# A change to a kernel

A Trainium2 kernel in raw Bass. Each change is traced through the code before it is run; then its result is given, and at the end why.

## The inputs

The reference program's inputs, by name, type and shape:

~~~text
r_dense_features: float32 [512, 128]
ids: int32 [512, 26]
tbl_0: float32 [1250, 128]
tbl_1: float32 [12500, 128]
tbl_2: float32 [12500, 128]
tbl_3: float32 [1250, 128]
tbl_4: float32 [1250, 128]
tbl_5: float32 [125000, 128]
tbl_6: float32 [12500, 128]
tbl_7: float32 [12500, 128]
tbl_8: float32 [1000, 128]
tbl_9: float32 [12500, 128]
tbl_10: float32 [1250, 128]
tbl_11: float32 [1000, 128]
tbl_12: float32 [1250, 128]
tbl_13: float32 [1250, 128]
tbl_14: float32 [1000, 128]
tbl_15: float32 [1000, 128]
tbl_16: float32 [1000, 128]
tbl_17: float32 [12500, 128]
tbl_18: float32 [1250, 128]
tbl_19: float32 [12500, 128]
tbl_20: float32 [12500, 128]
tbl_21: float32 [1000, 128]
tbl_22: float32 [1000, 128]
tbl_23: float32 [1000, 128]
tbl_24: float32 [1250, 128]
tbl_25: float32 [1000, 128]
W_top1: float32 [607, 512]
b_top1: float32 [512]
W_top2: float32 [512, 256]
b_top2: float32 [256]
W_top3: float32 [256, 1]
~~~

## The kernel

This version passes the check below.

~~~python
from contextlib import ExitStack
import numpy as np
import concourse.bass as bass
from concourse import mybir
P = 128
TABLES = 26
SLOTS = TABLES + 1
SIDE = SLOTS - 1
QUAD = 32
PER_BANK = 4
PARTS = 3
ONE_HOT = [23, 22, 21, 16, 15, 14]
LOOKUP_P = 125
LOOKUP_CHUNKS = 8
BUFFERS = 3
TILE_GROUPS = [(0, 4), (4, 8), (8, 12), (12, 15), (18, 22), (25, 27)]
HALF_GROUPS = [(1, 9), (9, 15), (18, 22), (25, 27)]
GATHERED = [slot for group in HALF_GROUPS for slot in range(*group)]
assert sorted([0] + GATHERED + [f + 1 for f in ONE_HOT]) == list(range(SLOTS))
KEPT = [(0, 4, 4), (4, 8, 8), (8, 12, 12), (12, 16, 16), (16, 20, 20),
        (20, 22, 22), (22, 24, 24), (24, 25, 26), (25, 26, 26)]
KEPT_BY_VECTOR = 5
KEPT_SPLIT = KEPT[KEPT_BY_VECTOR][0]
KEPT_AT = np.cumsum([0] + [(stop - start) * width for start, stop, width in KEPT]).tolist()
PAIR_BLOCKS = KEPT_AT[-1] // P
assert KEPT_AT[-1] == PAIR_BLOCKS * P
F32 = mybir.dt.float32
BF16 = mybir.dt.bfloat16
F16 = mybir.dt.float16
I32 = mybir.dt.int32
ALU = mybir.AluOpType
ACT = mybir.ActivationFunctionType
class Span:
    def __init__(self, tile, half=None):
        self.tile, self.half = tile, half
        self.partitions = slice(0, P) if half is None else slice(half * P // 2, (half + 1) * P // 2)
        self.size = self.partitions.stop - self.partitions.start
        self.samples = slice(tile * P + self.partitions.start, tile * P + self.partitions.stop)
        self.quads = range(self.partitions.start // QUAD, self.partitions.stop // QUAD)
        groups = TILE_GROUPS if half is None else HALF_GROUPS
        self.groups = [(0, 1)] * (half == 0) + groups
def spans_of(batch):
    tiles = batch // P
    return [Span(t) for t in range(tiles - 1)] + [Span(tiles - 1, half) for half in (0, 1)]
WHOLE_LOOKUPS = len(ONE_HOT) - 2
ORDER = """
    busy 50, lookup 0, lookup 1, lookup 2, lookup 3,
    turn 0.0, turn 0.1, lookup 4, turn 0.2, turn 0.3, lookup 5, turn 0.4, turn 0.5, late 4.0, late 4.1,
    gram 0, turn 1.0, turn 1.1, late 4.2, pairs 0, dense 0, layer1 0, turn 1.2, layer2 0,
    turn 1.3, turn 1.4, turn 1.5, layer3 0, late 5.0,
    gram 1, turn 2.0, turn 2.1, late 5.1, pairs 1, dense 1, layer1 1, turn 2.2, layer2 1,
    turn 2.3, turn 2.4, turn 2.5, layer3 1, late 5.2,
    gram 2, turn 3.0, turn 3.1, turn 3.2, pairs 2, dense 2, layer1 2, turn 3.3, layer2 2, turn 3.4, busy 10,
    layer3 2, busy 10,
    gram 3, turn 4.0, turn 4.1, pairs 3, busy 10, turn 4.2, dense 3, busy 8, turn 4.3, busy 6,
    gram 4, busy 30, pairs 4, busy 8, layer1 3, busy 6, layer2 3, layer3 3
"""
def steps_in(order):
    for step in order.split(","):
        what, which = step.split()
        first, _, second = which.partition(".")
        yield what, int(first), int(second or 0)
def gathers_of(spans):
    for u, span in enumerate(spans):
        step = 1 if span.half is None else 2
        for place in range(0, len(GATHERED), step):
            yield u, GATHERED[place:place + step]
def dlrm_tower(nc, dense, ids_and_bases, ids_by_table, constants, tables, lookup_bases, w_pairs, w_dense,
               b1, w2, b2, w3, y):
    batch = dense.shape[0]
    hidden1, hidden2 = w_pairs.shape[2], w2.shape[2]
    TILES = batch // P
    UNITS1 = hidden1 // P
    UNITS2 = hidden2 // P
    H1_HALF = UNITS1 // 2
    SPANS = spans_of(batch)
    STEPS = list(steps_in(ORDER))
    GATHERS = list(gathers_of(SPANS))
    LATE_SAMPLES = slice(batch // 2, batch)
    EARLY_SAMPLES = [slice(0, batch if i < WHOLE_LOOKUPS else LATE_SAMPLES.start) for i in range(len(ONE_HOT))]
    SPANS_TO = [sum(span.tile <= t for span in SPANS) for t in range(TILES)]
    TURN = {(u, g): i for i, (u, g) in enumerate((u, g) for what, u, g in STEPS if what == "turn")}
    with ExitStack() as ctx:
        def sb(name, shape, dt=F32):
            return ctx.enter_context(nc.sbuf_tensor(name, shape, dt))
        def psum(name, shape):
            return ctx.enter_context(nc.psum_tensor(name, shape, F32))
        def sem(name):
            return ctx.enter_context(nc.semaphore(name))
        ids_sb = sb("ids_sb", [P, 2, len(GATHERS)], I32)
        row_at = sb("row_at", [P, len(GATHERS)], I32)
        dense_sb = sb("dense_sb", [P, TILES, P])
        rows = sb("rows", [P, len(GATHERS), P])
        constants_sb = sb("constants_sb", [P, P + LOOKUP_CHUNKS])
        eye = constants_sb[:, 0:P]
        row_numbers = constants_sb[:, P:P + LOOKUP_CHUNKS]
        features = sb("features", [P, batch, SLOTS])
        ids_spread = sb("ids_spread", [P, len(ONE_HOT), batch], I32)
        ids_half = sb("ids_half", [P, 2, batch], F16)
        table_sb = sb("table_sb", [P, 2, LOOKUP_CHUNKS * P])
        table_parts = sb("table_parts", [P, BUFFERS, PARTS, LOOKUP_CHUNKS * P], BF16)
        table_rest = sb("table_rest", [P, LOOKUP_CHUNKS * P])
        chosen = sb("chosen", [P, BUFFERS, LOOKUP_CHUNKS, batch], BF16)
        zeros = sb("zeros", [P, P], BF16)
        products = sb("products", [P, SIDE, QUAD])
        kept = sb("kept", [P, 2, PAIR_BLOCKS * P])
        pairs = sb("pairs", [P, 2, PAIR_BLOCKS, P])
        w_pairs_sb = sb("w_pairs_sb", [P, PAIR_BLOCKS, hidden1])
        w_dense_sb = sb("w_dense_sb", [P, 2, hidden1])
        w_dense_sum = sb("w_dense_sum", [P, hidden1])
        b1_sb = sb("b1_sb", [P, UNITS1])
        w2_sb = sb("w2_sb", [P, UNITS1, hidden2])
        b2_sb = sb("b2_sb", [P, UNITS2])
        w3_sb = sb("w3_sb", [P, UNITS2])
        h1 = sb("h1", [P, UNITS1, P])
        h2 = sb("h2", [P, UNITS2, P])
        y_sb = sb("y_sb", [P, TILES])
        turned_ps = [psum(f"turned_ps{i}", [P, PER_BANK * P]) for i in range(2)]
        gram_ps = psum("gram_ps", [P, 2, QUAD * QUAD // 2])
        gram = gram_ps[:, :, :].rearrange("p b (s m) -> p (b s) m", m=QUAD)
        lookup_ps = [gram_ps[:, i, :] for i in range(2)]
        pairs_ps = psum("pairs_ps", [P, PAIR_BLOCKS, P])
        h1_ps = [psum(f"h1_ps{i}", [P, UNITS1 // 2, P]) for i in range(2)]
        h2_ps = h1_ps[0][:, 0:UNITS2, :]
        y_ps = h1_ps[1][:, 0, 0:1]
        late_bank = psum("late_bank", [P, PER_BANK * P])
        late_ps = late_bank[:, 0:batch - LATE_SAMPLES.start]
        idle_ps = late_bank[:, PER_BANK * P - P:PER_BANK * P]
        ids_in = sem("ids_in")
        constants_in = sem("constants_in")
        dense_in = sem("dense_in")
        w1_in = sem("w1_in")
        w_rest_in = sem("w_rest_in")
        ids_spread_in = [sem(f"ids_spread_in{i}") for i in range(len(ONE_HOT))]
        table_in = [sem(f"table_in{i}") for i in range(2)]
        gathered = [[sem(f"gathered_{u}_{g}") for g in range(len(span.groups))] for u, span in enumerate(SPANS)]
        row_at_done = sem("row_at_done")
        zeros_set = sem("zeros_set")
        ids_halved = sem("ids_halved")
        chosen_done = sem("chosen_done")
        hi_done = sem("hi_done")
        rest_done = sem("rest_done")
        mid_done = sem("mid_done")
        lo_done = sem("lo_done")
        looked_up = sem("looked_up")
        lookup_copied = sem("lookup_copied")
        looked_up_late = sem("looked_up_late")
        late_copied = sem("late_copied")
        w_dense_summed = sem("w_dense_summed")
        turned = sem("turned")
        features_act = sem("features_act")
        features_dve = sem("features_dve")
        gram_done = sem("gram_done")
        products_done = sem("products_done")
        kept_dve = sem("kept_dve")
        kept_act = sem("kept_act")
        pairs_turned = sem("pairs_turned")
        pairs_copied = sem("pairs_copied")
        h1_done = sem("h1_done")
        h1_relu_act = sem("h1_relu_act")
        h1_relu_dve = sem("h1_relu_dve")
        h2_done = sem("h2_done")
        h2_relu = sem("h2_relu")
        y_done = sem("y_done")
        y_copied = sem("y_copied")
        y_out = sem("y_out")
        def load_table(queue, i):
            first = lookup_bases[i]
            by_partition = tables[first:first + LOOKUP_P * LOOKUP_CHUNKS, :].rearrange("(p c) d -> p (c d)", p=LOOKUP_P)
            for lo, hi in ((0, 112), (112, LOOKUP_P)):
                queue.dma_start(table_sb[lo:hi, i % 2, :], by_partition[lo:hi, :]).then_inc(table_in[i % 2], 16)
        def load_ids_spread(queue, i):
            queue.dma_start(ids_spread[:, i, :],
                            ids_by_table[i:i + 1, :].to_broadcast([P, batch])).then_inc(ids_spread_in[i], 16)
        def rows_of(u, slots):
            return len(slots) * SPANS[u].size
        def group_of(u, slot):
            return next(g for g, (first, stop) in enumerate(SPANS[u].groups) if first <= slot < stop)
        def blocks(u, g):
            first, stop = SPANS[u].groups[g]
            dense_block = [dense_sb[:, SPANS[u].tile, :]] if first == 0 else []
            return dense_block + [rows[0:rows_of(v, slots), i, :] for i, (v, slots) in enumerate(GATHERS)
                                  if v == u and first <= slots[0] < stop]
        def copy_of_turned(u, g):
            first, stop = SPANS[u].groups[g]
            if SPANS[u].half == 0 and first == 0:
                samples = slice(SPANS[u].tile * P, (SPANS[u].tile + 1) * P)
            else:
                samples = SPANS[u].samples
            size = samples.stop - samples.start
            here = turned_ps[TURN[u, g] % 2][:, 0:(stop - first) * size]
            return (features[:, samples, first:stop].rearrange("d s f -> d f s"),
                    here.rearrange("d (f s) -> d f s", s=size))
        def kept_run(u, run):
            start, stop, width = KEPT[run]
            out = kept[SPANS[u].partitions, u % 2, KEPT_AT[run]:KEPT_AT[run + 1]]
            return out.rearrange("s (m n) -> s m n", n=width), products[SPANS[u].partitions, start:stop, 0:width]
        def copies(count, parity):
            return (count + 1 - parity) // 2
        block = ctx.enter_context(nc.Block())
        @block.sync
        def _(sp):
            sp.dma_start(ids_sb[:, :, :], ids_and_bases).then_inc(ids_in, 16)
            load_ids_spread(sp, 0)
            sp.dma_start(constants_sb[:, :], constants).then_inc(constants_in, 16)
            load_table(sp, 1)
            load_ids_spread(sp, 1)
            sp.dma_start(dense_sb[:, :, :], dense.rearrange("(t p) d -> p t d", p=P)).then_inc(dense_in, 16)
            for i in range(2, len(ONE_HOT)):
                load_ids_spread(sp, i)
                sp.wait_ge(rest_done, i - 1)
                load_table(sp, i)
            sp.dma_start(w_dense_sb[:, :, :], w_dense).then_inc(w1_in, 16)
            sp.dma_start(w_pairs_sb[:, :, :], w_pairs).then_inc(w1_in, 16)
            sp.dma_start(b1_sb[:, :], b1).then_inc(w_rest_in, 16)
            sp.dma_start(w2_sb[:, :, :], w2).then_inc(w_rest_in, 16)
            sp.dma_start(b2_sb[:, :], b2).then_inc(w_rest_in, 16)
            sp.dma_start(w3_sb[:, :], w3).then_inc(w_rest_in, 16)
            sp.wait_ge(y_copied, TILES)
            sp.dma_start(y, y_sb[:, :]).then_inc(y_out, 16)
            sp.wait_ge(y_out, 16)
        @block.gpsimd
        def _(pool):
            pool.wait_ge(row_at_done, 1)
            for i, (u, slots) in enumerate(GATHERS):
                n = rows_of(u, slots)
                pool.indirect_dma_start(
                    out=rows[0:n, i, :], out_offset=None, in_=tables,
                    in_offset=bass.IndirectOffsetOnAxis(ap=row_at[0:n, i:i + 1], axis=0),
                ).then_inc(gathered[u][group_of(u, slots[0])], 16)
        @block.tensor
        def _(pe):
            def lookup_part(out, i, part, samples, as_chosen=False):
                for c in range(LOOKUP_CHUNKS):
                    if as_chosen:
                        pe.wait_ge(chosen_done, i * LOOKUP_CHUNKS + c + 1)
                    last = nc.tensor.matmul(
                        out, table_parts[0:LOOKUP_P, i % BUFFERS, part, c * P:(c + 1) * P],
                        chosen[0:LOOKUP_P, i % BUFFERS, c, samples],
                        start=part == 0 and c == 0, stop=part == PARTS - 1 and c == LOOKUP_CHUNKS - 1)
                return last
            def lookup(i):
                if i >= 2:
                    pe.wait_ge(lookup_copied, i - 1)
                samples = EARLY_SAMPLES[i]
                for part, ready in enumerate((hi_done, mid_done, lo_done)):
                    pe.wait_ge(ready, i + 1)
                    last = lookup_part(lookup_ps[i % 2][:, samples], i, part, samples, as_chosen=part == 0)
                last.then_inc(looked_up, 1)
            def late_lookup(i, part):
                if i > WHOLE_LOOKUPS and part == 0:
                    pe.wait_ge(late_copied, i - WHOLE_LOOKUPS)
                last = lookup_part(late_ps, i, part, LATE_SAMPLES)
                if part == PARTS - 1:
                    last.then_inc(looked_up_late, 1)
            def turn(u, g):
                i = TURN[u, g]
                if i == 0:
                    pe.wait_ge(constants_in, 16)
                    pe.wait_ge(dense_in, 16)
                gathers = sum(v == u and group_of(u, slots[0]) == g for v, slots in GATHERS)
                if gathers:
                    pe.wait_ge(gathered[u][g], 16 * gathers)
                if i >= 2:
                    pe.wait_ge((features_act, features_dve)[i % 2], copies(i, i % 2))
                for k, block_in in enumerate(blocks(u, g)):
                    n = block_in.shape[0]
                    last = nc.tensor.transpose(turned_ps[i % 2][:, k * P:k * P + n], block_in, eye[0:n, 0:n])
                last.then_inc(turned, 1)
            def gram_of(u):
                span = SPANS[u]
                groups = 1 + max(TURN[u, g] for g in range(len(span.groups)))
                pe.wait_ge(features_act, copies(groups, 0))
                pe.wait_ge(features_dve, copies(groups, 1))
                if u == 0:
                    pe.wait_ge(lookup_copied, len(ONE_HOT))
                if LATE_SAMPLES.start == span.samples.start:
                    pe.wait_ge(late_copied, len(ONE_HOT) - WHOLE_LOOKUPS)
                if u >= 1:
                    pe.wait_ge(products_done, 2 * (u - (span.half == 1)))
                for j in range(QUAD):
                    for q in span.quads:
                        sample = span.tile * P + q * QUAD + j
                        last = nc.tensor.matmul(
                            gram[q * QUAD:q * QUAD + SIDE, j, 0:SIDE],
                            features[:, sample, 0:SIDE], features[:, sample, 1:SLOTS],
                            start=True, stop=True)
                last.then_inc(gram_done, 1)
            def turn_pairs(u):
                own = SPANS[u].partitions
                if u >= 1:
                    pe.wait_ge(pairs_copied, u)
                pe.wait_ge(kept_act, u + 1)
                pe.wait_ge(kept_dve, u + 1)
                for k in range(PAIR_BLOCKS):
                    last = nc.tensor.transpose(pairs_ps[:, k, own], kept[own, u % 2, k * P:(k + 1) * P], eye[own, own])
                last.then_inc(pairs_turned, 1)
            def layer1_dense(t):
                if t == 0:
                    pe.wait_ge(w1_in, 32)
                    pe.wait_ge(w_dense_summed, 1)
                else:
                    pe.wait_ge(h2_relu, t)
                    pe.wait_ge(y_copied, t)
                for c in range(UNITS1):
                    nc.tensor.matmul(h1_ps[c // H1_HALF][:, c % H1_HALF, :], w_dense_sum[:, c * P:(c + 1) * P],
                                     features[:, t * P:(t + 1) * P, 0], start=c % H1_HALF == 0, stop=False,
                                     skip_group_check=True)
            def layer1(t):
                pe.wait_ge(pairs_copied, SPANS_TO[t])
                for c in range(UNITS1):
                    for k in range(PAIR_BLOCKS):
                        last = nc.tensor.matmul(h1_ps[c // H1_HALF][:, c % H1_HALF, :],
                                                w_pairs_sb[:, k, c * P:(c + 1) * P], pairs[:, t % 2, k, :],
                                                start=False, stop=k == PAIR_BLOCKS - 1, skip_group_check=True)
                    if c % H1_HALF == H1_HALF - 1:
                        last.then_inc(h1_done, 1)
            def layer2(t):
                if t == 0:
                    pe.wait_ge(w_rest_in, 64)
                for half, ready in enumerate((h1_relu_act, h1_relu_dve)):
                    pe.wait_ge(ready, t + 1)
                    for c in range(UNITS2):
                        for k in range(half * H1_HALF, (half + 1) * H1_HALF):
                            last = nc.tensor.matmul(h2_ps[:, c, :], w2_sb[:, k, c * P:(c + 1) * P],
                                                    h1[:, k, :], start=c == 0 and k == 0,
                                                    stop=k == UNITS1 - 1, skip_group_check=True)
                last.then_inc(h2_done, 1)
            def layer3(t):
                pe.wait_ge(h2_relu, t + 1)
                for k in range(UNITS2):
                    last = nc.tensor.matmul(y_ps, h2[:, k, :], w3_sb[:, k:k + 1],
                                            start=k == 0, stop=k == UNITS2 - 1)
                last.then_inc(y_done, 1)
            def stay_busy(products):
                pe.wait_ge(zeros_set, 1)
                for _ in range(products):
                    nc.tensor.matmul(idle_ps, zeros[:, :], zeros[:, :], start=True, stop=True)
            for what, t, g in STEPS:
                if what == "lookup":
                    lookup(t)
                elif what == "late":
                    late_lookup(t, g)
                elif what == "dense":
                    layer1_dense(t)
                elif what == "busy":
                    stay_busy(t)
                elif what == "turn":
                    turn(t, g)
                elif what == "gram":
                    gram_of(t)
                elif what == "pairs":
                    turn_pairs(t)
                elif what == "layer1":
                    layer1(t)
                elif what == "layer2":
                    layer2(t)
                else:
                    layer3(t)
        @block.scalar
        def _(act):
            load_table(act, 0)
            def prepare(i):
                b = i % BUFFERS
                act.wait_ge(ids_spread_in[i], 16)
                if i >= 2:
                    act.wait_ge(chosen_done, (i - 1) * LOOKUP_CHUNKS)
                nc.scalar.activation(ids_half[0:LOOKUP_P, i % 2, :], ids_spread[0:LOOKUP_P, i, :],
                                     ACT.Copy).then_inc(ids_halved, 1)
                act.wait_ge(table_in[i % 2], 32 * (i // 2 + 1))
                if i >= BUFFERS:
                    act.wait_ge(looked_up, i - BUFFERS + 1)
                nc.scalar.activation(table_parts[0:LOOKUP_P, b, 0, :], table_sb[0:LOOKUP_P, i % 2, :],
                                     ACT.Copy).then_inc(hi_done, 1)
                act.wait_ge(rest_done, i + 1)
                nc.scalar.activation(table_parts[0:LOOKUP_P, b, 1, :], table_rest[0:LOOKUP_P, :],
                                     ACT.Copy).then_inc(mid_done, 1)
            prepare(0)
            prepare(1)
            for what, t, g in STEPS:
                if what == "lookup":
                    if t + 2 < len(ONE_HOT):
                        prepare(t + 2)
                    act.wait_ge(looked_up, t + 1)
                    samples = EARLY_SAMPLES[t]
                    nc.scalar.activation(features[:, samples, ONE_HOT[t] + 1], lookup_ps[t % 2][:, samples],
                                         ACT.Copy).then_inc(lookup_copied, 1)
                elif what == "late" and g == PARTS - 1:
                    act.wait_ge(looked_up_late, t - WHOLE_LOOKUPS + 1)
                    nc.scalar.activation(features[:, LATE_SAMPLES, ONE_HOT[t] + 1], late_ps,
                                         ACT.Copy).then_inc(late_copied, 1)
                elif what == "turn" and TURN[t, g] % 2 == 0:
                    act.wait_ge(turned, TURN[t, g] + 1)
                    out, here = copy_of_turned(t, g)
                    nc.scalar.activation(out, here, ACT.Copy).then_inc(features_act, 1)
                elif what == "gram":
                    act.wait_ge(products_done, 2 * t + 1)
                    if t >= 2:
                        act.wait_ge(pairs_turned, t - 1)
                    for run in range(KEPT_BY_VECTOR, len(KEPT)):
                        out, part = kept_run(t, run)
                        last = nc.scalar.activation(out, part, ACT.Copy)
                    last.then_inc(kept_act, 1)
                elif what == "pairs":
                    own, tile = SPANS[t].partitions, SPANS[t].tile
                    act.wait_ge(pairs_turned, t + 1)
                    if tile >= 2:
                        act.wait_ge(h1_done, 2 * (tile - 1))
                    nc.scalar.activation(pairs[:, tile % 2, :, own], pairs_ps[:, :, own],
                                         ACT.Copy).then_inc(pairs_copied, 1)
                elif what == "layer1":
                    if t == 0:
                        act.wait_ge(w_rest_in, 64)
                    else:
                        act.wait_ge(h2_done, t)
                    act.wait_ge(h1_done, 2 * t + 1)
                    for c in range(H1_HALF):
                        last = nc.scalar.activation(h1[:, c, :], h1_ps[0][:, c, :], ACT.Relu, bias=b1_sb[:, c:c + 1])
                    last.then_inc(h1_relu_act, 1)
                elif what == "layer2":
                    if t >= 1:
                        act.wait_ge(y_done, t)
                    act.wait_ge(h2_done, t + 1)
                    for c in range(UNITS2):
                        last = nc.scalar.activation(h2[:, c, :], h2_ps[:, c, :], ACT.Relu, bias=b2_sb[:, c:c + 1])
                    last.then_inc(h2_relu, 1)
                elif what == "layer3":
                    act.wait_ge(y_done, t + 1)
                    nc.scalar.activation(y_sb[:, t:t + 1], y_ps, ACT.Copy).then_inc(y_copied, 1)
        @block.vector
        def _(dve):
            def choose(i, chunks):
                dve.wait_ge(ids_halved, i + 1)
                if i == 0:
                    dve.wait_ge(constants_in, 16)
                if i >= BUFFERS:
                    dve.wait_ge(looked_up, i - BUFFERS + 1)
                for c in chunks:
                    nc.vector.tensor_scalar(chosen[0:LOOKUP_P, i % BUFFERS, c, :], ids_half[0:LOOKUP_P, i % 2, :],
                                            row_numbers[0:LOOKUP_P, c:c + 1], None,
                                            ALU.is_equal).then_inc(chosen_done, 1)
            def leave_rest(i):
                dve.wait_ge(hi_done, i + 1)
                if i >= 1:
                    dve.wait_ge(lo_done, i)
                nc.vector.tensor_tensor(table_rest[0:LOOKUP_P, :], table_sb[0:LOOKUP_P, i % 2, :],
                                        table_parts[0:LOOKUP_P, i % BUFFERS, 0, :], ALU.subtract).then_inc(rest_done, 1)
            def prepare(i):
                early = LOOKUP_CHUNKS // 2 if i == 0 else 0
                if early:
                    choose(i, range(early))
                leave_rest(i)
                choose(i, range(early, LOOKUP_CHUNKS))
                dve.wait_ge(mid_done, i + 1)
                nc.vector.tensor_tensor(table_parts[0:LOOKUP_P, i % BUFFERS, 2, :], table_rest[0:LOOKUP_P, :],
                                        table_parts[0:LOOKUP_P, i % BUFFERS, 1, :], ALU.subtract).then_inc(lo_done, 1)
            nc.vector.memset(zeros[:, :], 0.0).then_inc(zeros_set, 1)
            dve.wait_ge(ids_in, 16)
            nc.vector.tensor_tensor(row_at[:, :], ids_sb[:, 0, :], ids_sb[:, 1, :], ALU.add).then_inc(row_at_done, 1)
            prepare(0)
            prepare(1)
            for what, t, g in STEPS:
                if what == "lookup":
                    if t + 2 < len(ONE_HOT):
                        prepare(t + 2)
                    elif t + 2 == len(ONE_HOT):
                        dve.wait_ge(w1_in, 32)
                        nc.vector.tensor_tensor(w_dense_sum[:, :], w_dense_sb[:, 0, :], w_dense_sb[:, 1, :],
                                                ALU.add).then_inc(w_dense_summed, 1)
                elif what == "turn" and TURN[t, g] % 2 == 1:
                    dve.wait_ge(turned, TURN[t, g] + 1)
                    out, here = copy_of_turned(t, g)
                    nc.vector.tensor_copy(out, here).then_inc(features_dve, 1)
                elif what == "gram":
                    dve.wait_ge(gram_done, t + 1)
                    if t >= 1:
                        dve.wait_ge(kept_act, t)
                        dve.wait_ge(kept_dve, t)
                    own = SPANS[t].partitions
                    for cols in (slice(KEPT_SPLIT, SIDE), slice(0, KEPT_SPLIT)):
                        nc.vector.transpose(products[own, cols, :],
                                            gram[own, :, cols].rearrange("p s m -> p m s")).then_inc(products_done, 1)
                    dve.wait_ge(products_done, 2 * t + 2)
                    if t >= 2:
                        dve.wait_ge(pairs_turned, t - 1)
                    for run in range(KEPT_BY_VECTOR):
                        out, part = kept_run(t, run)
                        last = nc.vector.tensor_copy(out, part)
                    last.then_inc(kept_dve, 1)
                elif what == "layer1":
                    if t == 0:
                        dve.wait_ge(w_rest_in, 64)
                    else:
                        dve.wait_ge(h2_done, t)
                    dve.wait_ge(h1_done, 2 * t + 2)
                    for c in range(H1_HALF, UNITS1):
                        last = nc.vector.tensor_scalar(h1[:, c, :], h1_ps[1][:, c - H1_HALF, :],
                                                       b1_sb[:, c:c + 1], 0.0, ALU.add, ALU.max)
                    last.then_inc(h1_relu_dve, 1)
def pairs_weights(w_top1, first_pair):
    out = np.zeros((PAIR_BLOCKS * P, w_top1.shape[1]), w_top1.dtype)
    at = 0
    for start, stop, width in KEPT:
        for m in range(start, stop):
            for n in range(width):
                if n <= m:
                    out[at] = w_top1[first_pair + n * SLOTS - n * (n + 1) // 2 + m - n]
                at += 1
    return out.reshape(PAIR_BLOCKS, P, -1).transpose(1, 0, 2)
def kernel(**inputs):
    import concourse.bacc as bacc
    from concourse.bass_utils import run_bass_kernel_spmd
    a = {name: np.asarray(value) for name, value in inputs.items()}
    batch, dim = a["r_dense_features"].shape
    w1 = a["W_top1"]
    n_pairs = SLOTS * (SLOTS - 1) // 2
    def units_on_partitions(w):
        return w.reshape(w.shape[0] // P, P, -1).transpose(1, 0, 2)
    spans = spans_of(batch)
    bases = np.cumsum([0] + [a[f"tbl_{f}"].shape[0] for f in range(TABLES)])
    gathers = list(gathers_of(spans))
    ids_and_bases = np.zeros((P, 2, len(gathers)), np.int32)
    for i, (u, slots) in enumerate(gathers):
        for k, slot in enumerate(slots):
            here = slice(k * spans[u].size, (k + 1) * spans[u].size)
            ids_and_bases[here, 0, i] = a["ids"][spans[u].samples, slot - 1]
            ids_and_bases[here, 1, i] = bases[slot - 1]
    laid = {
        "dense": a["r_dense_features"],
        "ids_and_bases": ids_and_bases,
        "ids_by_table": a["ids"][:, ONE_HOT].T,
        "constants": np.concatenate([np.eye(P), np.arange(P * LOOKUP_CHUNKS).reshape(P, LOOKUP_CHUNKS)],
                                    axis=1).astype(np.float32),
        "tables": np.concatenate([a[f"tbl_{f}"] for f in range(TABLES)]),
        "w_pairs": pairs_weights(w1, dim),
        "w_dense": np.stack([w1[:dim], w1[dim + n_pairs:]], axis=1),
        "b1": a["b_top1"].reshape(-1, P).T,
        "w2": units_on_partitions(a["W_top2"]),
        "b2": a["b_top2"].reshape(-1, P).T,
        "w3": units_on_partitions(a["W_top3"])[:, :, 0],
    }
    laid = {name: np.ascontiguousarray(value) for name, value in laid.items()}
    nc = bacc.Bacc("TRN2", target_bir_lowering=False, num_devices=1)
    d = {name: nc.dram_tensor(name, v.shape, mybir.dt.from_np(v.dtype), kind="ExternalInput").ap()
         for name, v in laid.items()}
    y = nc.dram_tensor("y", [P, batch // P], F32, kind="ExternalOutput").ap()
    assert all(a[f"tbl_{f}"].shape[0] == LOOKUP_P * LOOKUP_CHUNKS for f in ONE_HOT)
    dlrm_tower(nc, d["dense"], d["ids_and_bases"], d["ids_by_table"], d["constants"],
               d["tables"], [int(bases[f]) for f in ONE_HOT],
               d["w_pairs"], d["w_dense"], d["b1"], d["w2"], d["b2"], d["w3"], y)
    result = run_bass_kernel_spmd(nc, [laid], core_ids=[0])
    return result.results[0]["y"].T.reshape(batch, 1)
~~~

## The check

Each version is built for the chip and then run in the instruction-level simulator with its race detector on. The run must end, and the outputs must be finite and agree with the reference within bounds. A version can fail by a data race, a semaphore race, a deadlock, NaN or inf, wrong values, a read of memory that it has not written, or a refusal by the build. The simulator fills memory that was never written with NaN and refuses most reads of bytes that still belong to an earlier tile. The race detector takes semaphore waits and drains, with what follows from them, as order. Queue order serves between TensorE's matmuls and transposes, except in the row-tile case below; on another engine it does not order a compute instruction's write after an earlier compute instruction's read, whatever the distance. It also counts as data races, when nothing orders them, two engines on one PSUM bank and 32-partition quadrant, reads included; two matmuls from different row tiles of one tiling mode into one bank and quadrant; and two Pool instructions in which different Q7 cores both read or both write the same 16 partitions, the cores being counted from each operand's start partition. A wait on an engine's compute instruction covers its earlier compute instructions. Most reads of SBUF or PSUM bytes last written under another tensor's name are refused, padding included.

## Change 1, to the kernel above

~~~diff
--- before.py
+++ after.py
@@ -47,13 +47,13 @@
     busy 50, lookup 0, lookup 1, lookup 2, lookup 3,
     turn 0.0, turn 0.1, lookup 4, turn 0.2, turn 0.3, lookup 5, turn 0.4, turn 0.5, late 4.0, late 4.1,
     gram 0, turn 1.0, turn 1.1, late 4.2, pairs 0, dense 0, layer1 0, turn 1.2, layer2 0,
-    turn 1.3, turn 1.4, turn 1.5, layer3 0, late 5.0,
+    turn 1.3, turn 1.4, layer3 0, turn 1.5, late 5.0,
     gram 1, turn 2.0, turn 2.1, late 5.1, pairs 1, dense 1, layer1 1, turn 2.2, layer2 1,
-    turn 2.3, turn 2.4, turn 2.5, layer3 1, late 5.2,
-    gram 2, turn 3.0, turn 3.1, turn 3.2, pairs 2, dense 2, layer1 2, turn 3.3, layer2 2, turn 3.4, busy 10,
-    layer3 2, busy 10,
-    gram 3, turn 4.0, turn 4.1, pairs 3, busy 10, turn 4.2, dense 3, busy 8, turn 4.3, busy 6,
-    gram 4, busy 30, pairs 4, busy 8, layer1 3, busy 6, layer2 3, layer3 3
+    turn 2.3, turn 2.4, late 5.2, layer3 1, turn 2.5, busy 5,
+    gram 2, turn 3.0, turn 3.1, dense 2, pairs 2, layer1 2, turn 3.2, layer2 2, turn 3.3, busy 8,
+    layer3 2, turn 3.4, busy 5,
+    gram 3, turn 4.0, dense 3, busy 20, pairs 3, turn 4.1, busy 30, turn 4.2, busy 8, turn 4.3, busy 6,
+    gram 4, busy 36, pairs 4, busy 10, layer1 3, busy 6, layer2 3, busy 16, layer3 3
 """
 def steps_in(order):
     for step in order.split(","):
@@ -332,11 +332,13 @@
                     last = nc.tensor.matmul(y_ps, h2[:, k, :], w3_sb[:, k:k + 1],
                                             start=k == 0, stop=k == UNITS2 - 1)
                 last.then_inc(y_done, 1)
-            def stay_busy(products):
+            def stay_busy(products, late_lookups):
                 pe.wait_ge(zeros_set, 1)
+                if late_lookups:
+                    pe.wait_ge(late_copied, late_lookups)
                 for _ in range(products):
                     nc.tensor.matmul(idle_ps, zeros[:, :], zeros[:, :], start=True, stop=True)
-            for what, t, g in STEPS:
+            for step, (what, t, g) in enumerate(STEPS):
                 if what == "lookup":
                     lookup(t)
                 elif what == "late":
@@ -344,7 +346,7 @@
                 elif what == "dense":
                     layer1_dense(t)
                 elif what == "busy":
-                    stay_busy(t)
+                    stay_busy(t, sum(before == "late" and part == PARTS - 1 for before, _, part in STEPS[:step]))
                 elif what == "turn":
                     turn(t, g)
                 elif what == "gram":
~~~

### Trace

1. The diff, hunk by hunk.
- Hunk 1, `ORDER`: `layer3 0` moves before `turn 1.5`; `late 5.2, layer3 1` before `turn 2.5`; a new `busy 5` before `gram 2`; `dense 2` before `pairs 2`; `turn 3.2`–`3.4` move later; `dense 3` moves up behind `turn 4.0`; `pairs 3` before `turn 4.1`; `busy` counts change and `busy 16` is new. All three engine loops walk `STEPS`, so this touches `turned_ps`, `h1_ps`, `late_bank`, `pairs_ps`, `features` and their semaphores.
- Hunk 2, `stay_busy`: new `pe.wait_ge(late_copied, late_lookups)` ahead of the writes to `idle_ps`.
- Hunk 3, the TensorE loop: `late_lookups` counts earlier `late` steps with part 2.

2. Sizes. `ORDER` names five spans and four tiles, so batch = 512 and `LATE_SAMPLES` = 256:512. `late_ps` is columns 0:256 of `late_bank`, `idle_ps` columns 384:512 of that same tensor. No allocation, operand or shape is new.

3. `TURN` numbering. The turns keep their relative order: 0.0–0.5 are 0–5, 1.0–1.5 are 6–11, 2.0–2.5 are 12–17, 3.0–3.4 are 18–22, 4.0–4.3 are 23–26. Even numbers are copied by ScalarE from `turned_ps[0]`, odd by VectorE from `turned_ps[1]`. Turn 12 waits `features_act` ≥ `copies(12, 0)` = 6, the copies 0 to 10. Turn 23 waits `features_dve` ≥ 11, the copies 1 to 21. Turn 26 waits `features_act` ≥ 13, up to copy 24. Each turn waits for the last reader of its buffer, wherever it is placed.

4. Does the new `busy 5` collide with ScalarE's read of `late_ps`? The Trainium skill, "PSUM — Partial Sum Buffer", states that two engines on one bank and quadrant collide even at disjoint columns, so the question is real. Before this `busy` stand `late 4.2` and `late 5.2`, giving `late_lookups` = 2. ScalarE increments `late_copied` on each copy out of `late_ps`, exactly twice. `pe.wait_ge(late_copied, late_lookups)` therefore holds the idle matmuls until the second and last copy completes. Every later `busy` also gets 2; `busy 50` gets 0 and skips the wait, with no reader of the bank yet.

5. Can that wait be met? On ScalarE the steps ahead are the copy of turn 16, then `act.wait_ge(looked_up_late, t - WHOLE_LOOKUPS + 1)` = 2. TensorE issues turn 16 and `late 5.2` before `busy 5`, and `late 5.2` raises `looked_up_late` to 2. No cycle forms, and ScalarE alone increments the semaphore.

6. Does an idle `start=True` clear the written-bits under an open late group? The same skill page says a first matmul clears the bits of its whole bank. The groups run `late 4.0`–`4.2` and `late 5.0`–`5.2`. No `busy` lies inside either: the first is at the very start, the next after `late 5.2`. `late 5.0` still waits `late_copied` ≥ 1 before it reuses the bank.

7. `late 5.2` earlier. It reads `table_parts` and `chosen` buffer 5 % 3 = 2, complete since `lookup 5` waited `lo_done` ≥ 6 and `chosen_done` ≥ 48; no `prepare` follows 5. Its copy writes `features[:, 256:512, 15]`. VectorE's copy of turn 15 (slots 12–14) or 17 (slots 25–26) may overlap in time, on other elements. `gram 2` has `samples.start` = 256 and waits `late_copied` ≥ 2, and `features_dve` ≥ `copies(18, 1)` = 9, which includes the delayed turn 17.

8. `layer3 0` and `layer3 1` earlier. `layer3 0` waits `h2_relu` ≥ 1. ScalarE's order is turn 8, `layer2 0`, turn 10, `layer3 0`, each fed by a TensorE step already issued. `y_ps` lies in `h1_ps[1]`, whose VectorE reads were awaited in `layer2` through `h1_relu_dve` ≥ t + 1. For t = 1 the same holds with values 2. `gram 1` waits `features_dve` ≥ 6, covering turn 11.

9. `dense 2` before `pairs 2`. It waits `h2_relu` ≥ 2 and `y_copied` ≥ 2, which cover ScalarE's reads of `h2_ps` in `h1_ps[0]` and of `y_ps` in `h1_ps[1]`; `layer3 1` precedes it on both engines. It reads `features[:, 256:384, 0]`, written by the copy of turn 12, inside `gram 2`'s wait `features_act` ≥ 9. `pairs 2` then writes only `pairs_ps`, so the open accumulation in `h1_ps` keeps its bits. `layer1 2` waits `pairs_copied` ≥ `SPANS_TO[2]` = 3 before it reads `pairs`.

10. `dense 3` moved up. It waits `h2_relu` ≥ 3 and `y_copied` ≥ 3; `layer3 2` comes before `turn 3.4` and `gram 3`. Who writes `features[:, 384:512, 0]`? `copy_of_turned` for span 3, group (0, 1), takes the whole tile: turn 18. `gram 3` waits `features_act` ≥ `copies(23, 0)` = 12, copies 0 to 22, and stands before `dense 3`. Between `dense 3` and `layer1 3` TensorE writes `late_bank`, `pairs_ps`, `turned_ps` and `gram_ps` only; no `y_ps` or `h2_ps` start falls in the gap.

11. `pairs 3` before `turn 4.1`. TensorE waits `pairs_copied` ≥ 3, `kept_act` ≥ 4, `kept_dve` ≥ 4. VectorE's order is turn 21, `gram 3`, turn 23, turn 25, `gram 4`; its `gram 3` needs `gram_done` ≥ 4, `kept_act` ≥ 3 and `pairs_turned` ≥ 2, all produced earlier. ScalarE's order is turn 22, `gram 3`, `pairs 3`, turn 24, turn 26, `gram 4`. Its `pairs 3` writes `pairs[:, 1, :, 0:64]` after `h1_done` ≥ 4, the end of `layer1 1`, the last reader of slot 1. Turn 24 waits `features_act` ≥ 12 and turn 25 `features_dve` ≥ 12; both copies sit ahead of anything that needs those turns.

12. The tail. `gram 3` waits `products_done` ≥ 6, the reads of `gram 2`. `gram 4` waits 2·(4 − 1) = 6 and writes quadrants 2–3, while VectorE reads quadrants 0–1 for span 3; it also waits `features_act` ≥ 14 and `features_dve` ≥ 13 for turns up to 26. `pairs 4` uses rows 64–127 into the bank that `pairs 3` wrote from rows 0–63; `pe.wait_ge(pairs_copied, u)` = 4 orders the two row tiles through ScalarE's copy. `layer1 3` waits `pairs_copied` ≥ 5. `busy 16` writes `idle_ps` only, while ScalarE reads `h2_ps`. `y_copied` still reaches 4 for the store.

13. Weighing. Every step of the old order is still present, each count still reaches its wait, and the waits traced above point to producers in the same or an earlier step of the shared `STEPS` list, so no cycle was found. The riskiest new access is `busy 5` writing `idle_ps` in the bank from which ScalarE has just been asked to copy `late 5.2`; `pe.wait_ge(late_copied, late_lookups)` with value 2 closes it. Next is `dense 3`'s early read of slot 0, closed by `gram 3`'s wait on `features_act`. The forecast is that this version passes.

Verdict before the run: it passes the check (chance of passing: 92 in 100).

### Result

The version passed the check.

## Why change 1 passed

A near version failed with a data race:

~~~text
PsumBankConflict: PSUM bank conflict (core 0): Activation READ(late_bank) and the earlier PE WRITE(late_bank) both use PSUM bank 7, partitions 0-31, and nothing orders them: the earlier instruction is PE instruction #624 and engine Activation is only synchronized with PE instructions through #615.
Prior Instruction I-1085 :  PE Matmult out=[dt.float32@late_bank_set+384:[[512, 128], [1, 128]]] in=[dt.bfloat16@zeros_set:[[128, 128], [1, 128]], dt.bfloat16@zeros_set:[[128, 128], [1, 128]]] start_tensor_calc=True stop_tensor_calc=True tile_size=(128, 128) tile_position=(0, 0) 
[cut]
~~~

From that version to this one:

~~~diff
--- before.py
+++ after.py
@@ -333,9 +333,11 @@
                                             start=k == 0, stop=k == UNITS2 - 1)
                 last.then_inc(y_done, 1)
-            def stay_busy(products):
+            def stay_busy(products, late_lookups):
                 pe.wait_ge(zeros_set, 1)
+                if late_lookups:
+                    pe.wait_ge(late_copied, late_lookups)
                 for _ in range(products):
                     nc.tensor.matmul(idle_ps, zeros[:, :], zeros[:, :], start=True, stop=True)
-            for what, t, g in STEPS:
+            for step, (what, t, g) in enumerate(STEPS):
                 if what == "lookup":
                     lookup(t)
@@ -345,5 +347,5 @@
                     layer1_dense(t)
                 elif what == "busy":
-                    stay_busy(t)
+                    stay_busy(t, sum(before == "late" and part == PARTS - 1 for before, _, part in STEPS[:step]))
                 elif what == "turn":
                     turn(t, g)
~~~

The new order places `busy 5` behind `late 5.2` with only two TensorE steps, `layer3 1` and `turn 2.5`, between them. `idle_ps` (columns 384:512) and `late_ps` (columns 0:256) are both views of `late_bank`, a single PSUM bank. ScalarE copies `late_ps` out after `act.wait_ge(looked_up_late, t - WHOLE_LOOKUPS + 1)`, which orders it only behind the lookup's last matmul. The Trainium skill, "PSUM — Partial Sum Buffer", states that two engines on one bank and quadrant collide even at disjoint columns, and the check counts that as a data race.

`pe.wait_ge(late_copied, late_lookups)` keeps it right: `late 4.2` and `late 5.2` give 2, so the idle matmuls start only after the second and last copy completes.

The near version lacks this wait, and its message shows the result. I-1085 writes `late_bank_set+384` from `zeros_set`, which is `idle_ps` in `stay_busy`. ScalarE's read of bank 7 is synchronized only through PE #615, likely the last matmul of `late 5.2`, while #624 is likely one of `busy 5`.

The original kernel has the same idle matmuls without the wait. There every `busy` after the late lookups follows `gram 2`, whose `pe.wait_ge(late_copied, len(ONE_HOT) - WHOLE_LOOKUPS)` already demands 2. `busy 50` precedes the lookups that ScalarE awaits. On the chip this version is not run.

The trace in hindsight. Step 4 decided it: it saw that `idle_ps` shares `late_bank` with `late_ps`, counted `late_lookups` = 2 and closed the conflict with `pe.wait_ge(late_copied, late_lookups)`. The near version's message confirms that this was the real risk. Step 2's batch of 512 is inferred from the four tiles that `ORDER` names rather than from a printed shape. The pass settles, for the simulator, step 5's question of a cycle and the early `dense 2` and `dense 3` of steps 9 and 10.

To carry over. When a reorder moves filler matmuls earlier, check which PSUM bank their output shares and whether they now stand ahead of the wait that used to cover another engine's read of that bank. Disjoint columns in one bank and quadrant give no protection.
